# A change to a kernel

A Trainium2 kernel in raw Bass. Each change is traced through the code before it is run; then its result is given, and at the end why.

## The inputs

The reference program's inputs, by name, type and shape:

~~~text
x: float32 [2, 256, 256]
ctx_1024: float32 [2, 4096, 256]
mask_BxS2_bk0: bool [2, 4096]
mask_BxS2_ik0: int32 [2, 4096]
L0_xattn_Wq: float32 [256, 256]
L0_xattn_bq: float32 [256]
L0_xattn_Wk: float32 [256, 256]
L0_xattn_bk: float32 [256]
L0_xattn_Wv: float32 [256, 256]
L0_xattn_bv: float32 [256]
L0_xattn_Wo: float32 [256, 256]
L0_xattn_bo: float32 [256]
L0_attn_scale1: float32 [256]
L0_attn_scale2: float32 [256]
L0_attn_gamma: float32 [256]
L0_attn_qkv_w: float32 [768, 256]
L0_attn_proj_w: float32 [256, 256]
L0_attn_proj_b: float32 [256]
L0_attn_conv1_w: float32 [512, 256]
L0_attn_conv1_b: float32 [512]
L0_attn_conv2_w: float32 [256, 512]
L0_attn_conv2_b: float32 [256]
L0_ffn_w1_w: float32 [1024, 256]
L0_ffn_w1_s: float32 [1024]
L0_ffn_w2_w: float32 [1024, 256]
L0_ffn_w2_s: float32 [1024]
L0_ffn_h1_w: float32 [1024, 1024]
L0_ffn_h1_s: float32 [1024]
L0_ffn_h2_w: float32 [1024, 1024]
L0_ffn_h2_s: float32 [1024]
L0_ffn_w3_w: float32 [256, 1024]
L0_ffn_w3_s: float32 [256]
L1_xattn_Wq: float32 [256, 256]
L1_xattn_bq: float32 [256]
L1_xattn_Wk: float32 [256, 256]
L1_xattn_bk: float32 [256]
L1_xattn_Wv: float32 [256, 256]
L1_xattn_bv: float32 [256]
L1_attn_Wq: float32 [256, 256]
L1_attn_Wk: float32 [256, 256]
L1_attn_Wv: float32 [256, 256]
L1_attn_gamma: float32 [1]
L1_ffn_gate_w: float32 [8, 256]
L1_ffn_w_gate: float32 [8, 128, 256]
L1_ffn_w_up: float32 [8, 128, 256]
L1_ffn_w_down: float32 [8, 256, 128]
L2_xattn_Wq: float32 [256, 256]
L2_xattn_bq: float32 [256]
L2_xattn_Wk: float32 [256, 256]
L2_xattn_bk: float32 [256]
L2_xattn_Wv: float32 [256, 256]
L2_xattn_bv: float32 [256]
L2_attn_W_k: float32 [256, 256]
L2_attn_W_v: float32 [256, 256]
L2_attn_W_o: float32 [256, 256]
L2_ffn_router_w: float32 [256, 8]
L2_ffn_router_b: float32 [8]
L2_ffn_routed_w1: float32 [8, 256, 128]
L2_ffn_routed_w3: float32 [8, 256, 128]
L2_ffn_routed_w2: float32 [8, 128, 256]
L2_ffn_shared_w1: float32 [2, 256, 128]
L2_ffn_shared_w3: float32 [2, 256, 128]
L2_ffn_shared_w2: float32 [2, 128, 256]
L3_xattn_q_w: float32 [256, 256]
L3_xattn_q_b: float32 [256]
L3_xattn_k_w: float32 [256, 256]
L3_xattn_k_b: float32 [256]
L3_xattn_v_w: float32 [256, 256]
L3_xattn_v_b: float32 [256]
L3_attn_Wq: float32 [256, 256]
L3_attn_Wk: float32 [256, 256]
L3_attn_Wv: float32 [512, 256]
L3_attn_Wg: float32 [512, 256]
L3_attn_Wo: float32 [256, 512]
L3_attn_gnorm_w: float32 [128]
L3_ffn_wq: float32 [256, 256]
L3_ffn_bq: float32 [256]
L3_ffn_wk: float32 [256, 256]
L3_ffn_bk: float32 [256]
L3_ffn_wv: float32 [256, 256]
L3_ffn_bv: float32 [256]
L3_ffn_wo: float32 [256, 256]
L3_ffn_bo: float32 [256]
L3_ffn_ln1_g: float32 [256]
L3_ffn_ln1_b: float32 [256]
L3_ffn_ln2_g: float32 [256]
L3_ffn_ln2_b: float32 [256]
L3_ffn_wr: float32 [256, 8]
L3_ffn_w1: float32 [8, 256, 1024]
L3_ffn_b1: float32 [8, 1024]
L3_ffn_w2: float32 [8, 1024, 256]
L3_ffn_b2: float32 [8, 256]
~~~

## The kernel

This version passes the check below. Parts that the changes do not touch are left out, as marked.

~~~python
import itertools
from contextlib import ExitStack
import numpy as np
import concourse.bass as bass
from concourse import mybir
ALU = mybir.AluOpType
ACT = mybir.ActivationFunctionType
F32 = mybir.dt.float32
BF16 = mybir.dt.bfloat16
U8 = mybir.dt.uint8
I32 = mybir.dt.int32
AX = mybir.AxisListType.X
T = 512
KEYS = 4096
BIG = float(2 ** 30)
MINUS2 = float(np.array([0xBF80BF80], np.uint32).view(np.float32)[0])
PACK = {
    "c": [("ident", 128), ("triu", 128), ("iota8", 32), ("ones", 128)],
    "s0": [("Wq", 512), ("Wk", 512), ("Wv", 512), ("Wo", 512), ("bq", 2), ("bk", 2), ("bv", 2), ("bo", 256)],
    "s1": [("qkv", 1536), ("proj", 512), ("conv1", 1024), ("conv2", 1024), ("s1", 2), ("s2", 2),
           ("gamma", 256), ("pb", 256), ("c1b", 4), ("c2b", 256), ("bd16", 128)],
    "s2": [("w1", 2048), ("w2", 2048), ("w3", 2048), ("w1s", 8), ("w2s", 8), ("h1s", 8), ("h2s", 8), ("w3s", 256)],
    "s2h": [(f"h{i}", 1024) for i in range(16)],
# ... lines 24 to 27 left out
    "s7": [("Wkp", 1024), ("Wk", 512), ("Wvp", 1024), ("Wo", 1024), ("bd32", 128), ("nsel", 128),
           ("dsel", 128), ("rows", 4)],
# ... lines 30 to 34 left out
    "s11": [("Wq", 1024), ("Wk", 1024), ("Wv", 512), ("Wo", 1024), ("bq", 4), ("bk", 4), ("bv", 256), ("bo", 256),
            ("g1", 2), ("b1n", 2), ("g2", 2), ("b2n", 2), ("wr", 16), ("b1", 64), ("b2", 256), ("dsel", 128),
# ... lines 37 to 39 left out
def places():
    at, where, span = 0, {}, {}
    for stage, entries in PACK.items():
        start = at
        for name, cols in entries:
            where[stage, name] = (at - start, cols)
            at += cols
        span[stage] = (start, at - start)
    return where, span, at
WHERE, SPAN, TOTAL = places()
class Silent:
    def then_inc(self, *a):
        return self
    def op(self, *a, **k):
        return self
    wait_ge = dma_start = matmul = transpose = activation = copy = mul = op
    tensor_scalar = tensor_tensor = tensor_copy = tensor_reduce = reciprocal = op
    memset = bn_stats = bn_aggr = scalar_tensor_tensor = op
class Program:
    def __init__(self, name, e, semaphore, at):
        self.name, self.e, self.semaphore, self.at = name, e, semaphore, at
        self.count, self.seen, self.latest = {}, {}, None
    def inc(self, what, *point, by=1):
        what = f"{self.name}_{what}"
        self.count[what] = self.count.get(what, 0) + by
# ... lines 65 to 70 stand in the diff
        self.at["end", self.name, stage] = self.latest
    def wait_ge(self, *points):
        need = {}
        for p in points:
            if p is None:
                continue
            what, value = self.at.get(p, (None, 0))
            assert what or type(self.e) is Silent, p
            if value > max(self.seen.get(what, 0), need.get(what, 0)):
                need[what] = value
        for what, value in need.items():
            self.seen[what] = value
            self.e.wait_ge(self.semaphore(what), value)
    def wait_last(self):
        what, value = self.latest
# ... lines 86 to 88 left out
class Banks:
    def __init__(self, has):
        self.has, self.busy, self.rings = has, {}, []
    def ring(self, *slots):
        self.rings.append(Ring(self, slots))
        return self.rings[-1]
# ... lines 95 to 100 left out
class Ring:
    def __init__(self, banks, slots):
        self.banks, self.slots, self.i = banks, slots, 0
    def take(self, use, *gone):
        slot = self.slots[self.i % len(self.slots)]
        self.i += 1
        before = [p for b in slot for p in self.banks.busy.get(b, ())]
        for b in slot:
            self.banks.busy[b] = gone
        assert self.banks.has.setdefault(use, slot) == slot, use
        return slot[0], before
def mm(te, o, pairs, first=True, final=True):
    n = len(pairs)
    for k, (l, r) in enumerate(pairs):
        last = te.matmul(o, l, r, start=first and k == 0, stop=final and k == n - 1, skip_group_check=True)
    return last
def mat(a, kt):
    return a.rearrange("p (k o) -> p k o", k=kt)
def tok(i):
    return slice(i * 128, i * 128 + 128)
def up8(a):
    return a.unsqueeze(2).to_broadcast([128, 4, 8])
def perceiver(nc, pack, x_in, ctx_n, ctx_t, mask0, mask1, rows9, out):
    with ExitStack() as ctx:
        def sb(name, shape, dt=F32):
            return ctx.enter_context(nc.sbuf_tensor(name, shape, dt))
        PS = ctx.enter_context(nc.psum_tensor("PS", [128, 8, 512], F32))
# ... lines 128 to 130 left out
        H = sb("H", [128, 4, 256])
        HT = sb("HT", [128, 2, 512])
        CST = sb("CST", [128, SPAN["c"][1]])
        SM = sb("SM", [128, 1200])
        AR = sb("AR", [128, 15640])
        CNf = CN[:].rearrange("p a b -> p (a b)")
        CTf = CT[:].rearrange("p a b -> p (a b)")
        Hf = H[:].rearrange("p a b -> p (a b)")
        named, at, has = {}, {}, {}
# ... lines 140 to 143 left out
        def view(base, off, *shape):
            n = int(np.prod(shape))
            a = base[:, off:off + n]
            if len(shape) == 2:
                a = a.rearrange("p (a b) -> p a b", b=shape[1])
            if len(shape) == 3:
                a = a.rearrange("p (a b c) -> p a b c", b=shape[1], c=shape[2])
            if len(shape) == 4:
                a = a.rearrange("p (a b c d) -> p a b c d", b=shape[1], c=shape[2], d=shape[3])
            return a
# ... lines 154 to 156 left out
        def sm(*shape):
            n = int(np.prod(shape))
            a = view(SM, sm_at[0], *shape)
            sm_at[0] += n
            assert sm_at[0] < 1150
            return a
        def placed(stage, base, off, first=None, end=None):
            names = [name for name, _ in PACK[stage]]
            a = names.index(first) if first else 0
            b = names.index(end) if end else len(names)
            lo = WHERE[stage, names[a]][0]
            hi = WHERE[stage, names[b]][0] if b < len(names) else SPAN[stage][1]
# ... lines 169 to 172 left out
            start = SPAN[stage][0]
            return got, (base[:, off:off + hi - lo], pack[:, start + lo:start + hi])
# ... lines 175 to 178 left out
        banks = Banks(has)
        PB = banks.ring((0,), (1,), (2,), (3,), (4,), (5,))
        def bank(*use):
            return PS[:, banks.of(*use)[0], :]
        KEEP = CST[:, 0:256].bitcast(BF16)
        def keep_pe(pe, n, *name, b=None):
# ... lines 185 to 187 left out
            for _ in range(n):
# ... lines 189 to 196 left out
        def warm(ac, func):
            ac.wait_ge(("one",), ("warmed", warmed[0] - 1) if warmed[0] else None)
            ac.e.activation(one, one, func).then_inc(*ac.inc("warm", "warmed", warmed[0]))
            warmed[0] += 1
        def end_act(ac, stage):
            warm(ac, ACT.Sqrt)
            ac.end(stage)
        def norm_dve(dv, s, src, dst, mv, rs, *points, name="h", scale=1.0, eps=1e-5):
            ve = dv.e
            dv.wait_ge(*points)
            ve.tensor_scalar(rs, mv[:, :, 1], scale, eps, ALU.mult, ALU.add).then_inc(*dv.inc("norm", name + "_var", s))
            dv.wait_ge((name + "_var", s))
            ve.reciprocal(rs, rs).then_inc(*dv.inc("norm", name + "_inv", s))
            for i in range(4):
                dv.wait_ge((name + "_rs", s))
                ve.tensor_scalar(dst[:, i, :], src[:, i, :], mv[:, i, 0:1], rs[:, i:i + 1], ALU.subtract,
                                 ALU.mult).then_inc(*dv.inc("norm", name, s, i))
        def stats_dve(dv, s, src, st, mv, i, name, *points):
            dv.wait_ge(*points)
            dv.e.bn_stats(st[:, i, :], src[:, i, :]).then_inc(*dv.inc("norm", name + "_st", s, i))
            dv.wait_ge((name + "_st", s, i))
            dv.e.bn_aggr(mv[:, i, :], st[:, i, :]).then_inc(*dv.inc("norm", name + "_mv", s, i))
        def norm_act(ac, s, rs, name="h"):
# ... lines 220 to 225 left out
        def rms_act(ac, s, name, src, junk, ss, rs, *points):
            for i in range(4):
                ac.wait_ge(*points[i])
                ac.e.activation(junk[:, i, :], src[:, i, :], ACT.Square, accum_out=ss[:, i:i + 1]).then_inc(
# ... lines 230 to 232 left out
        def rms_dve(dv, s, name, src, dst, ss, rs):
# ... lines 234 to 238 left out
            for i in range(4):
                dv.wait_ge((name + "_rs", s))
                ve.tensor_scalar(dst[:, i, :], src[:, i, :], rs[:, i:i + 1], None, ALU.mult).then_inc(
                    *dv.inc("norm", name, s, i))
        def turn_pe(pe, s, name, src, rows, gone):
            for i in range(4):
                b, before = PB.take((name, s, i), *gone(i))
                pe.wait_ge(*before, (rows, s, i), ("cst",))
                pe.e.transpose(PS[:, b, 0:128], src[:, i, 0:128], ident)
                pe.e.transpose(PS[:, b, 128:256], src[:, i, 128:256], ident).then_inc(
                    *pe.inc("turned", name + "_ps", s, i))
        def turn_out(pr, s, name, dst, which):
            for i in range(which, 4, 2):
                pr.wait_ge((name + "_ps", s, i))
                copy = pr.e.copy if which else pr.e.tensor_copy
                copy(dst[:, :, tok(i)], bank(name, s, i)[:, 0:256].rearrange("p (k t) -> p k t", k=2)).then_inc(
# ... lines 255 to 257 left out
        def add_row_pool(pl, s, row, *points):
            for i in range(4):
                pl.wait_ge(*points)
                pl.e.tensor_tensor(X[:, i, :], X[:, i, :], row, ALU.add).then_inc(*pl.inc("row", "row", s, i))
        def add_x_dve(dv, s, i, use, *points):
            dv.wait_ge(*points)
# ... lines 264 to 292 left out
        def job_halves(kind, n):
            if kind == "k":
                b2, m, c = KEY_JOBS[n]
                s0 = b2 * KEYS + c * 512
# ... lines 297 to 300 left out
        def job_half_pe(pe, ring, kind, n, half):
            cols, pairs, first, final = job_halves(kind, n)[half]
# ... lines 303 to 314 left out
        def job_act(ac, kind, n):
# ... lines 316 to 321 left out
            else:
# ... lines 323 to 325 left out
                ac.e.copy(v[:, :, :, 0:16], ps.rearrange("p (y h r) -> p y h r", y=2, r=16)).then_inc(
# ... lines 327 to 330 left out
        def job_pool(pl, kind, n):
# ... lines 332 to 338 left out
            ge.tensor_tensor(r, r, p[:, 0, :], ALU.subtract).then_inc(*pl.inc("split", "rest", 9, n))
# ... lines 340 to 342 left out
            ge.tensor_tensor(p[:, 2, :], r, p[:, 1, :], ALU.subtract).then_inc(*pl.inc("split", "p2", 9, n))
# ... lines 344 to 351 left out
        def jobs_pool(pl, place, *points):
            for kind, n in JOBS[place]:
                if kind == "k":
                    pl.wait_ge(*points)
                job_pool(pl, kind, n)
        def job_sp(sp, kind, n):
            if kind == "k":
                b2, m, c = KEY_JOBS[n]
                sp.wait_ge(("p2", 9, n))
                sp.e.dma_start(kd9[:, b2, m * 128:m * 128 + 128, c * 512:c * 512 + 512].rearrange("s p t -> p s t"),
                               KP9[n % 2]).then_inc(*sp.lands(f"k_out{n % 2}", "stored", kind, n))
# ... lines 363 to 375 left out
        def begin_act(ac, s, rs, name="h"):
# ... lines 377 to 414 left out
        def xattn(s, W, scale, places, masked):
# ... lines 416 to 421 left out
            OT, CX = HT, Hf.rearrange("p (k t) -> p k t", k=2)
# ... lines 423 to 427 left out
            def pe_part(pe):
# ... lines 429 to 471 left out
                src, Wf, ready = OT, Wv, [("ot", s, i) for i in range(4)]
                if project:
# ... lines 474 to 478 left out
                    src, Wf, ready = CX, mat(W["Wo"], 2), [("cx", s, m) for m in range(2)]
                for i in range(4):
                    b, before = PB.take(("y", s, i), ("x", s, i))
                    pe.wait_ge(*before, *ready)
                    mm(te, PS[:, b, 0:256], [(src[:, kt, tok(i)], Wf[:, kt, :]) for kt in range(2)]).then_inc(
# ... lines 484 to 554 left out
            def act_part(ac):
                ae = ac.e
# ... lines 557 to 564 left out
                for m in range(2):
                    ac.wait_ge(("q2_ps", s, m), ("qt", s, 0), ("qt", s, 1))
                    ae.copy(QN[:, m, :], bank("q2", s, m)).then_inc(*ac.inc("proj", "qn", s, m))
                for what, i, c in xattn_steps():
# ... lines 569 to 572 left out
                    if what == "exps":
                        o = S[i % 2][:, c * 1024:c * 1024 + 1024]
                        ac.wait_ge(("nb", s, i))
                        ae.activation(o, o, ACT.Exp, bias=nb[:, i:i + 1], accum_out=rs[:, i, c:c + 1]).then_inc(
                            *ac.inc("exp", "e", s, i, c))
                    if what == "turn" and c % 2 == 1:
                        ac.wait_ge(("pt_ps", s, i, c), mix_before(i, c), ("q2_ps", s, 1))
                        ae.copy(PT[(i * 8 + c) % 4], bank("pt", s, i, c)).then_inc(*ac.inc("turn", "pt", s, i, c))
# ... lines 581 to 599 left out
        def sync_0(sp):
            se = sp.e
            se.dma_start(*cst_load).then_inc(*sp.lands("cst", "cst"))
            se.dma_start(X[:], x_in.rearrange("b (i p) d -> p (b i) d", p=128)).then_inc(*sp.lands("x_in", "x_in"))
            se.dma_start(*w0_load).then_inc(*sp.lands("w0", "w", 0))
            for b in range(2):
                se.dma_start(MW[b], mask0[b:b + 1, :].partition_broadcast(128)).then_inc(*sp.lands(f"mu{b}", "mu", b))
                for q in range(4 * b, 4 * b + 4):
                    se.dma_start(CT[:, :, q * 1024:q * 1024 + 1024], ctx_t[:, :, q * 1024:q * 1024 + 1024]).then_inc(
# ... lines 609 to 611 left out
            se.dma_start(*w9_load).then_inc(*sp.lands("w9", "w", 9))
            se.dma_start(MI9.rearrange("p (b t) -> p b t", b=2), mask1.rearrange("b (p t) -> p b t", p=128)).then_inc(
# ... lines 614 to 616 left out
            se.dma_start(*qkv_load).then_inc(*sp.lands("w1", "w", 1))
            sp.wait_ge(("bound", 1, 7))
            se.dma_start(*s1_load).then_inc(*sp.lands("w1b", "wb", 1))
# ... lines 620 to 641 left out
        w1 = [("w", 1), ("wb", 1)]
        bm = [(b, m) for b in range(2) for m in range(2)]
        def pe_1(pe):
# ... lines 645 to 649 left out
            for m in range(2):
                b, before = PB.take(("q", 1, m), ("qsq", 1, m))
                pe.wait_ge(*before, *zt, *w1)
# ... lines 653 to 666 left out
            for b2, m in bm:
                q = QF1[:, m, b2 * 256:b2 * 256 + 256]
                b, before = PB.take(("at", 1, b2, m), ("at", 1, b2, m))
                pe.wait_ge(*before, ("km", 1, b2, m), ("ks", 1, b2, m), ("q", 1, 0), ("q", 1, 1))
# ... lines 671 to 674 left out
            for i in range(4):
# ... lines 676 to 678 left out
                pe.wait_ge(*before, ("at", 1, i // 2, 0), ("at", 1, i // 2, 1))
# ... lines 680 to 695 left out
        def dve_1(dv):
            ve = dv.e
            after(dv, 1)
            norm_dve(dv, 1, X, Z1, xmv, s1_rs[1], *x_norm(1), name="z", scale=256.0, eps=0.0)
            def scaled(name, col):
                for i in range(4):
                    for kt in range(2):
                        dv.wait_ge((name + "_ps", 1, i), *w1)
# ... lines 704 to 710 left out
            for b2, m in bm:
# ... lines 712 to 718 left out
                ve.tensor_scalar(KS1[:, b2, m, :], W1["bd16"], c, None, ALU.mult).then_inc(
                    *dv.inc("mixed", "ks", 1, b2, m))
            for b2, m in bm:
                ps, t = bank("at", 1, b2, m), tmp1[:, b2, m * 256:m * 256 + 256]
# ... lines 723 to 727 left out
                ve.tensor_tensor(OT1[:, m, b2 * 256:b2 * 256 + 256], ps[:, 0:256], t, ALU.mult).then_inc(
                    *dv.inc("mixed", "at", 1, b2, m))
# ... lines 730 to 734 left out
                ve.tensor_tensor(y, y, HB1[:, i, :], ALU.add).then_inc(*dv.inc("proj", "yh", 1, i))
# ... lines 736 to 746 left out
        def act_1(ac):
            ae = ac.e
            begin_act(ac, 1, s1_rs[1], "z")
            norm_act(ac, 1, s1_rs[0])
            warm(ac, ACT.Exp)
            jobs_act(ac, JOBS["t1"])
            for m in range(2):
                ac.wait_ge(("q_ps", 1, m))
                ae.activation(QF1[:, m, :], bank("q", 1, m), ACT.Square).then_inc(*ac.inc("square", "qsq", 1, m))
                ac.wait_ge(("qsq", 1, m))
                ae.activation(QF1[:, m, :], QF1[:, m, :], ACT.Exp, scale=-0.5).then_inc(*ac.inc("exp", "q", 1, m))
            for i in range(4):
                ac.wait_ge(("kv_ps", 1, i))
                ae.activation(KV1[:, i, 0:256], bank("kv", 1, i)[:, 0:256], ACT.Square).then_inc(
                    *ac.inc("square", "ksq", 1, i))
                ac.wait_ge(("ksq", 1, i))
                ae.activation(KV1[:, i, 0:256], KV1[:, i, 0:256], ACT.Exp, scale=-0.5).then_inc(*ac.inc("exp", "k", 1, i))
            warm(ac, ACT.Sqrt)
# ... lines 765 to 767 left out
            warm(ac, ACT.Gelu)
            jobs_act(ac, JOBS["t1b"])
            for m in range(4):
                ac.wait_ge(("hd_ps", 1, m), *[("at", 1, b2, m2) for b2, m2 in bm])
                ae.activation(HD1[:, m, :], bank("hd", 1, m), ACT.Gelu, bias=W1["c1b"][:, m:m + 1]).then_inc(
                    *ac.inc("gelu", "hd", 1, m))
            end_act(ac, 1)
        def pool_1(pl):
            ge = pl.e
            pl.wait_ge(*w1)
            ge.tensor_tensor(W1["pb"], W1["pb"], W1["gamma"], ALU.mult).then_inc(*pl.inc("row", "pbg", 1))
            ge.tensor_tensor(W1["c2b"], W1["c2b"], W1["gamma"], ALU.mult).then_inc(*pl.inc("row", "c2g", 1))
            for i in range(4):
                pl.wait_ge(("h", 1, i), ("pbg", 1))
                ge.tensor_tensor(HB1[:, i, :], H[:, i, :], W1["pb"], ALU.add).then_inc(*pl.inc("row", "hb", 1, i))
            jobs_pool(pl, "b1", *[("zt", 1, i, 1) for i in range(4)])
            jobs_pool(pl, "t1")
            for i in range(4):
                pl.wait_ge(("yh", 1, i), *[("z2", 1, j) for j in range(4)])
                ge.tensor_tensor(Y1[:, i, :], Y1[:, i, :], X[:, i, :], ALU.add).then_inc(*pl.inc("row", "xy", 1, i))
            for i in range(4):
                pl.wait_ge(("xy", 1, i), ("c2g", 1))
                ge.tensor_tensor(Y1[:, i, :], Y1[:, i, :], W1["c2b"], ALU.add).then_inc(*pl.inc("row", "xyb", 1, i))
            jobs_pool(pl, "t1b")
# ... lines 792 to 809 stand in the diff
                    *pe.inc("proj", "g_ps", 2, m))
                b, before = PB.take(("u", 2, m), ("h0", 2, m))
# ... lines 812 to 830 stand in the diff
            ve = dv.e
# ... lines 832 to 842 stand in the diff
                    *dv.inc("proj", "y", 2, i))
                dv.wait_ge(("y", 2, i))
                ve.tensor_tensor(X[:, i, :], X[:, i, :], H[:, i, :], ALU.add).then_inc(*dv.inc("x", "x", 2, i))
                x_done(dv, 2, i, ("x", 2, i))
            dv.end(2)
        def act_2(ac):
            ae = ac.e
            begin_act(ac, 2, s2_rs)
# ... lines 851 to 868 stand in the diff
            pl.end(2)
        W3, w3_load = placed("s3", AR, 4096)
        def sync_2(sp):
            se = sp.e
# ... lines 873 to 893 stand in the diff
        def sync_3(sp):
            jobs_sp(sp, "b3", "t3")
            load_context(sp, 3, 1)
            sp.wait_ge(("pt_ps", 3, 2, 7))
            sp.e.dma_start(*w4_load).then_inc(*sp.lands("w4", "w", 4))
            load_context(sp, 6, 0)
        sm_begin()
        s4_rs = sm(4)
        FT4, GT4 = view(AR, 0, 2, 512), view(AR, 1024, 2, 512)
        HV4 = view(AR, 2048, 4, 256)
        P4, PT4 = view(AR, 3072, 4, 256), view(AR, 4096, 4, 256)
        mx4, nb4, sum4, ri4 = sm(4), sm(4), sm(4), sm(4)
        fg4 = [("f", 0), ("f", 1), ("g", 0), ("g", 1)]
        def pe_4(pe):
# ... lines 908 to 911 left out
            for n, m in fg4:
                w = mat(W4["Wq" if n == "f" else "Wk"], 2)
# ... lines 914 to 917 left out
            for i in range(4):
                b, before = PB.take(("v", 4, i), ("v", 4, i))
                pe.wait_ge(*before)
                mm(te, PS[:, b, 0:256], [(HT[:, kt, tok(i)], mat(W4["Wv"], 2)[:, kt, :]) for kt in range(2)]).then_inc(
# ... lines 922 to 934 left out
        def evict_4(pr, which):
            copy = pr.e.copy if which else pr.e.tensor_copy
            for n, m in fg4[which::2]:
                pr.wait_ge((n + "_ps", 4, m))
                copy((FT4 if n == "f" else GT4)[:, m, :], bank(n, 4, m)).then_inc(*pr.inc("proj", n, 4, m))
            for i in range(which, 4, 2):
                pr.wait_ge(("v_ps", 4, i))
                copy(HV4[:, i, :], bank("v", 4, i)[:, 0:256]).then_inc(*pr.inc("proj", "v", 4, i))
        def turned_4(pr, which):
            copy = pr.e.copy if which else pr.e.tensor_copy
            for i in range(which, 4, 2):
                pr.wait_ge(("pt_ps", 4, i))
                copy(PT4[:, i, :], bank("pt", 4, i)[:, 0:256]).then_inc(*pr.inc("turn", "pt", 4, i))
# ... lines 948 to 971 left out
        def act_4(ac):
            begin_act(ac, 4, s4_rs)
            warm(ac, ACT.Exp)
# ... lines 975 to 990 left out
        def sync_4(sp):
            after(sp, 4)
            sp.e.dma_start(*w5_load).then_inc(*sp.lands("w5", "w", 5))
            jobs_sp(sp, "b4", "t4")
        def first_of_max_dve(dv, s, name, src, top, w, m, oh, *points):
            ve = dv.e
            dv.wait_ge(*points)
            ve.tensor_reduce(top, src, AX, ALU.max).then_inc(*dv.inc("route", name + "_top", s))
            dv.wait_ge((name + "_top", s))
            ve.tensor_tensor(w, src, up8(top), ALU.is_equal).then_inc(*dv.inc("route", name + "_eq", s))
# ... lines 1001 to 1013 left out
        def logits_dve(dv, s, lg, row=None):
# ... lines 1015 to 1027 left out
        def rows8_dve(dv, s, dst):
            dv.wait_ge(("rt_ps", s))
            dv.e.tensor_copy(dst, PS[0:8, banks.of("rt", s)[0], :]).then_inc(*dv.inc("route", "rt", s))
        ACC = [PS[:, 6 + i // 2, (i % 2) * 256:(i % 2) * 256 + 256] for i in range(4)]
        def experts(s, W, n, n_gated, R, RT, work, gate_first):
# ... lines 1033 to 1071 left out
            def dve_part(dv):
                ve = dv.e
                rows8_dve(dv, s, RT)
                for e in range(n):
                    g, h, rb = GB[e % 2], HB[e % 3], RB[e % 2]
                    h_free = ("down", s, e - 3) if e > 2 else None
                    if gate_first:
                        dv.wait_ge(("g_ps", s, e), ("rb", s, e), gate_gone(e - 2) if e > 1 else None)
                        ve.tensor_tensor(g, bank("g", s, e), rb, ALU.mult).then_inc(*dv.inc("expert", "g", s, e))
                        dv.wait_ge(("u_ps", s, e), h_free)
# ... lines 1082 to 1084 left out
                    else:
                        dv.wait_ge(("u_ps", s, e), ("g", s, e), h_free)
# ... lines 1087 to 1096 left out
            def act_part(ac):
                ae = ac.e
                for e in range(n):
                    g, rb = GB[e % 2], RB[e % 2]
                    if e < n_gated:
                        ac.wait_ge(("rb_ps", s, e), row_gone(e - 2) if e > 1 else None)
                        ae.copy(rb, bank("rb", s, e)).then_inc(*ac.inc("expert", "rb", s, e))
                    if gate_first:
                        ac.wait_ge(("g", s, e))
                        ae.activation(g, g, ACT.Silu).then_inc(*ac.inc("expert", "silu", s, e))
                    else:
                        ac.wait_ge(("g_ps", s, e), gate_gone(e - 2) if e > 1 else None)
                        ae.activation(g, bank("g", s, e), ACT.Silu).then_inc(*ac.inc("expert", "g", s, e))
# ... lines 1110 to 1112 left out
        lg5, top5, eq5, m5, oh5 = sm(4, 8), sm(4), sm(4, 8), sm(4), sm(4, 8)
# ... lines 1114 to 1147 left out
        def sync_5(sp):
            after(sp, 5)
            sp.e.dma_start(*w6_load).then_inc(*sp.lands("w6", "w", 6))
# ... lines 1151 to 1153 left out
        def sync_6(sp):
# ... lines 1155 to 1157 left out
            sp.e.dma_start(*w7_load).then_inc(*sp.lands("w7", "w", 7))
        ROWS = (0, 0, 0, 1, 1, 2)
        COLS = (0, 1, 2, 0, 1, 0)
        def split_r_dve(dv, key, x, r, bias, scale, *points):
            dv.wait_ge(*points)
            dv.e.tensor_scalar(r, x, bias, scale, ALU.add, ALU.mult).then_inc(*dv.inc("split", "r", *key))
        def split_p0_act(ac, key, p, r, *points):
            ac.wait_ge(("r", *key), *points)
            ac.e.copy(p, r).then_inc(*ac.inc("split", "p0", *key))
        def split_d_dve(dv, key, p, r):
            dv.wait_ge(("p0", *key))
            dv.e.tensor_tensor(r, r, p, ALU.subtract).then_inc(*dv.inc("split", "rest", *key))
        def split_p1_act(ac, key, p, r):
            ac.wait_ge(("rest", *key))
            ac.e.copy(p, r).then_inc(*ac.inc("split", "p1", *key))
        def split_p2_pool(pl, key, p, r, p1):
            pl.wait_ge(("p1", *key))
            pl.wait_last()
            pl.e.tensor_tensor(p, r, p1, ALU.subtract).then_inc(*pl.inc("split", "p2", *key))
# ... lines 1177 to 1198 left out
        def attention(s, QP, KP, VP, CTX, PT, RC, dsel, scale, ready, out, extra=(None, None), free=None):
# ... lines 1200 to 1246 left out
            def act_part(ac):
                for what, u in attention_steps():
                    b2, g, cols = of_unit(u)
                    if what == "score":
                        for y in range(2):
                            b = banks.of("st", s, u, y)[0]
                            ac.wait_ge(("st_ps", s, u), ("mix", s, u - R) if u >= R else None)
                            ac.e.activation(PT[u % R][:, 2 * y:2 * y + 2, :], PS[:, b:b + 2, :], ACT.Exp,
                                            scale=scale).then_inc(*ac.inc("exp", "e", s, u, y))
# ... lines 1256 to 1274 left out
        def values_dve(dv, s, VP, row=None):
# ... lines 1276 to 1279 left out
                    dv.e.tensor_copy(by_head(VP[:, n, :]), p).then_inc(*dv.inc("proj", "v", s, n))
# ... lines 1281 to 1378 left out
        def sync_7(sp):
            se = sp.e
# ... lines 1381 to 1455 left out
        M_ROWS = [slice(64 * e, 64 * e + 49) for e in range(2)]
        R_ROWS = [slice(64 * e, 64 * e + 50) for e in range(2)]
# ... lines 1458 to 1467 left out
        AHEAD = 10
# ... lines 1469 to 1524 left out
        def pe_9(pe):
# ... lines 1526 to 1531 left out
            def best(g, e, b, y):
                b2, pr, _ = of_pair(g // 8)
# ... lines 1534 to 1537 left out
            def score_bank(p, s, e):
                ring = SR9 if 8 * p + s // 2 + AHEAD < 128 else LR9
# ... lines 1540 to 1542 left out
            def score(p, s, e, b, z, rest):
                _, pr, cols = of_pair(p)
                rows, keys = (R_ROWS[e], KR_9[p % 3]) if rest else (M_ROWS[e], KM9[p % 4])
# ... lines 1546 to 1548 left out
            def best_beside(g, e, p, s):
                b, bs = best_bank(g, e), score_bank(p, s, 1 - e)
                for y in range(2):
                    z = best(g, e, b, y)
                    score(p, s, 1 - e, bs, y, 0)
                    last = score(p, s, 1 - e, bs, y, 1)
# ... lines 1555 to 1601 left out
            for what, n, k in pair_steps():
# ... lines 1603 to 1617 left out
                if what == "mix":
                    p, s = n // 16, n % 16
                    b2, pr, _ = of_pair(p)
# ... lines 1621 to 1627 left out
        def dve_9(dv):
# ... lines 1629 to 1650 left out
            def turn_rows(p):
                _, pr, cols = of_pair(p)
# ... lines 1653 to 1655 left out
                    ve.tensor_copy(QQ9[r, pr, 1, cols], bank("rows", p)[:, 0:128].bitcast(BF16)[r, :]).then_inc(
                        *dv.inc("turn", "mrow", 9, p))
# ... lines 1658 to 1661 left out
            for what, n, k in itertools.chain(start_steps(), pair_steps()):
# ... lines 1663 to 1670 left out
                if what == "finish":
                    b2, pr, _ = of_pair(n)
# ... lines 1673 to 1686 left out
        def act_9(ac):
            ae = ac.e
# ... lines 1689 to 1746 left out
        def fetch_m(sp, p, *points):
            b2, pr, _ = of_pair(p)
# ... lines 1749 to 1758 left out
        def fetch_r(sp, p, *points):
            b2, pr, _ = of_pair(p)
# ... lines 1761 to 1770 left out
        def sync_9(sp):
            se = sp.e
# ... lines 1773 to 1916 left out
        def turned_out_10(pr, which):
            copy = pr.e.copy if which else pr.e.tensor_copy
# ... lines 1919 to 1922 left out
        def act_10(ac):
            ae = ac.e
# ... lines 1925 to 1956 left out
        ER = [view(CTf, 0, 4096), view(CTf, 8192, 4096), view(AR, 11100, 4096), view(CTf, 4096, 4096)]
        def load_expert(sp, e, *points):
            s0 = SPAN["s11e"][0] + e * 4096
# ... lines 1960 to 1994 left out
        B11 = banks.ring((0, 1, 2, 3), (4, 5, 6, 7))
# ... lines 1996 to 2018 left out
        def pe_11(pe):
# ... lines 2020 to 2062 left out
            for n in range(7):
                first = n + 1 if n < 3 else 4 if n == 3 else n + 1
# ... lines 2065 to 2067 left out
            for what, e in expert_steps():
# ... lines 2069 to 2089 left out
                if what == "hidden":
                    w1 = mat(ER[e % 4][:, 0:2048], 2)
# ... lines 2092 to 2097 left out
                if what == "result":
                    w2 = mat(ER[e % 4][:, 2048:4096], 8)
# ... lines 2100 to 2255 left out
        def act_11(ac):
            ae = ac.e
# ... lines 2258 to 2270 left out
            for i in (1, 3):
                for kt in range(2):
                    ac.wait_ge(("ht_ps", "11b", i))
                    ae.activation(HT[:, kt, tok(i)], bank("ht", "11b", i)[:, tok(kt)], ACT.Identity,
                                  scale=W11["g2"][:, kt:kt + 1], bias=W11["b2n"][:, kt:kt + 1]).then_inc(
# ... lines 2276 to 2278 left out
            for what, e in expert_steps():
                p = e % 2
                if what == "dispatch":
                    for kt in range(2):
                        ac.wait_ge(("bt_ps", e), ("hh_ps", e - 2, 1) if e > 1 else ("y_ps", 11, 3))
                        ae.activation(BT11[p][:, kt, :], bank("bt", e)[:, tok(kt)], ACT.Identity,
                                      scale=W11["g2"][:, kt:kt + 1], bias=W11["b2n"][:, kt:kt + 1]).then_inc(
# ... lines 2286 to 2310 left out
        def sync_11(sp):
            se = sp.e
# ... lines 2313 to 2395 left out
        def _(eng):
            sync_program(Program("sp", eng, semaphore, at))
        @block.tensor
        def _(eng):
            tensor_program(Program("pe", eng, semaphore, at))
        @block.vector
        def _(eng):
            vector_program(Program("dve", eng, semaphore, at))
        @block.scalar
        def _(eng):
            scalar_program(Program("act", eng, semaphore, at))
        @block.gpsimd
        def _(eng):
# ... lines 2409 to 2470 left out
def _pack(a):
# ... lines 2472 to 2520 left out
    b2 = np.zeros((128, 256), np.float32)
# ... lines 2522 to 2529 left out
    for stage, entries in PACK.items():
        for name, cols in entries:
            o, _ = WHERE[stage, name]
# ... lines 2533 to 2562 left out
~~~

## The check

Each version is built for the chip and then run in the instruction-level simulator with its race detector on. The run must end, and the outputs must be finite and agree with the reference within bounds. A version can fail by a data race, a semaphore race, a deadlock, NaN or inf, wrong values, a read of memory that it has not written, or a refusal by the build. The simulator fills memory that was never written with NaN and refuses most reads of bytes that still belong to an earlier tile.

## Change 1, to the kernel above

~~~diff
--- before.py
+++ after.py
@@ -65,6 +65,10 @@
         assert self.at.get(point, (what,))[0] == what, point
         self.latest = self.at[point] = (what, self.count[what])
         return self.semaphore(what), by
+    def marks(self, what, points):
+        for p in points:
+            made = self.inc(what, *p, by=int(p == points[0]))
+        return made[0], 1
     def lands(self, what, *point):
         return self.inc(what, *point, by=16)
     def end(self, stage):
@@ -792,18 +796,33 @@
             pl.end(1)
         sm_begin()
         s2_rs = sm(4)
+        WS5, WS2 = sm(4, 128), sm(4, 128)
+        WS1 = view(HT[:].rearrange("p a b -> p (a b)"), 0, 4, 128)
         W2 = {}
         for name, cols in PACK["s2"]:
             W2[name] = AR[:, 8192 + WHERE["s2", name][0]:8192 + WHERE["s2", name][0] + cols]
-        hA2, hB2 = view(AR, 0, 8, 512), view(AR, 4096, 8, 512)
-        w12, w22, w32 = mat(W2["w1"], 2), mat(W2["w2"], 2), mat(W2["w3"], 8)
-        HW2 = [Hf.rearrange("p (a b) -> p a b", b=128)] + [view(AR, 8192 + 1024 * k, 8, 128) for k in range(4)]
+        hA2, hB2 = view(AR, 0, 8, 512), view(AR, 8192, 8, 512)
+        w12, w22, w32 = mat(W2["w1"], 2), mat(W2["w2"], 2), view(AR, 6144, 8, 256)
+        HW2 = [[view(AR, at + 512 * k, 4, 128) for k in range(4)] for at in (6144, 4096)]
+        RS1, RS6, RS7 = view(Hf, 0, 4, 256), view(AR, 12288, 4, 256), view(AR, 13312, 4, 256)
+        UP2 = (0, 4, 1, 5, 2, 6, 3, 7)
+        ST2 = banks.ring(*[(k,) for k in range(8)])
+        def half(l, j):
+            return slice(256 * (j ^ l), 256 * (j ^ l) + 256)
+        def quarters(l, a, k0=0, k1=4):
+            return [a[:, 4 * i + k0:4 * i + k1, half(l, j)] for i in range(2) for j in range(2)]
+        def places_2(l, m):
+            return [(hB2, hA2)[l][:, m + 4 * i, half(l, j)] for i in range(2) for j in range(2)]
+        def rows_2(l, part, ks=range(4)):
+            if l == 0:
+                return [("h0", 2, k + 4 * (part > 20)) for k in ks]
+            return [("h1", {11: 12, 12: 11, 21: 22, 22: 21}[part], k) for k in ks]
         def pe_2(pe):
             te = pe.e
             begin_pe(pe, 2)
             turn_all(pe, 2, "ht", H, "h")
             jobs_pe(pe, "t2")
-            for m in range(8):
+            for m in UP2:
                 b, before = PB.take(("g", 2, m), ("g", 2, m))
                 pe.wait_ge(*before, *ht_all(2), ("w12", m // 2))
                 mm(te, PS[:, b, :], [(w12[:, kt, tok(m)], HT[:, kt, :]) for kt in range(2)]).then_inc(
@@ -812,19 +831,35 @@
                 pe.wait_ge(*before)
                 mm(te, PS[:, b, :], [(w22[:, kt, tok(m)], HT[:, kt, :]) for kt in range(2)]).then_inc(
                     *pe.inc("proj", "u_ps", 2, m))
-            src, dst = hA2, hB2
+            def product(b, weights, rows, first, final):
+                return mm(te, PS[:, b, 0:256], [(weights[:, k, :], rows[:, k, :]) for k in range(4)], first, final)
             for l in range(2):
-                for m in range(8):
-                    b, before = PB.take(("l", 2, l, m), (f"h{l + 1}", 2, m))
-                    pe.wait_ge(*before, ("hw", l * 8 + m), *[(f"h{l}", 2, k) for k in range(8)])
-                    w = HW2[(l * 8 + m) % 5]
-                    mm(te, PS[:, b, :], [(w[:, kt, :], src[:, kt, :]) for kt in range(8)]).then_inc(
-                        *pe.inc("proj", "l_ps", 2, l, m))
-                src, dst = dst, src
+                B11, B12, B21, B22 = quarters(l, (hA2, hB2)[l])
+                for m in range(4):
+                    A11, A12, A21, A22 = HW2[m % 2]
+                    b5, before = ST2.take(("m5", l, m), (f"h{l + 1}", 12, m), ("u", l, m))
+                    pe.wait_ge(*before, ("ws5", l, m), *rows_2(l, 22))
+                    product(b5, WS5, B22, True, False).then_inc(*pe.inc("proj", "m5_ps", l, m))
+                    b2, before = ST2.take(("m2", l, m), (f"h{l + 1}", 21, m), ("t", l, m))
+                    pe.wait_ge(*before, ("ws2", l, m), *rows_2(l, 11))
+                    product(b2, WS2, B11, True, False).then_inc(*pe.inc("proj", "m2_ps", l, m))
+                    b1, before = ST2.take(("m1", l, m), ("c22", l, m))
+                    pe.wait_ge(*before, ("ws1", l, m), *[("rs1", l, k) for k in range(4)])
+                    product(b1, WS1, RS1, True, False).then_inc(*pe.inc("proj", "m1_ps", l, m))
+                    pe.wait_ge(("m25", l, m), *[("rs4", l, k) for k in range(4)])
+                    product(b2, A22, B21, False, True).then_inc(*pe.inc("proj", "c21_ps", l, m))
+                    pe.wait_ge(("m5", l, m), *[("rs3", l, k) for k in range(4)])
+                    product(b5, A11, B12, False, True).then_inc(*pe.inc("proj", "c12_ps", l, m))
+                    pe.wait_ge(("m1", l, m), ("ws6", l, m), *[("rs6", l, k) for k in range(4)])
+                    product(b1, A21, RS6, False, True).then_inc(*pe.inc("proj", "c22_ps", l, m))
+                    b7, before = ST2.take(("m7", l, m), ("c11", l, m))
+                    pe.wait_ge(*before, ("ws7", l, m), *[("rs7", l, k) for k in range(4)])
+                    product(b7, A12, RS7, True, True).then_inc(*pe.inc("proj", "m7_ps", l, m))
             for i in range(4):
                 b, before = PB.take(("y", 2, i), ("y", 2, i))
-                pe.wait_ge(*before, ("w3", 2), *[("h2", 2, k) for k in range(8)])
-                mm(te, PS[:, b, 0:256], [(src[:, m, tok(i)], w32[:, m, :]) for m in range(8)]).then_inc(
+                pe.wait_ge(*before, ("w3", 2), *[("h2", part, k) for part in ((12, 22), (11, 21))[i // 2]
+                                                 for k in range(4)])
+                mm(te, PS[:, b, 0:256], [(hA2[:, m, tok(i)], w32[:, m, :]) for m in range(8)]).then_inc(
                     *pe.inc("proj", "y_ps", 2, i))
             pe.end(2)
         def dve_2(dv):
@@ -832,11 +867,100 @@
             after(dv, 2)
             norm_dve(dv, 2, X, H, xmv, s2_rs, *x_norm(2))
             turn_out(dv, 2, "ht", HT, 0)
-            for m in range(8):
+            def weights_52(l, m):
+                A11, A12, A21, A22 = HW2[m % 2]
+                l0, m0 = (l, m - 1) if m else (0, 3)
+                dv.wait_ge(("hw", l, m, 0), ("m5_ps", l0, m0) if l or m else None)
+                ve.tensor_tensor(WS5, A11, A12, ALU.add).then_inc(*dv.inc("weights", "ws5", l, m))
+                dv.wait_ge(("hw", l, m, 1), ("m2_ps", l0, m0) if l or m else None)
+                ve.tensor_tensor(WS2, A21, A22, ALU.add).then_inc(*dv.inc("weights", "ws2", l, m))
+            def weights_1(l, m):
+                A11, A12, A21, A22 = HW2[m % 2]
+                l0, m0 = (l, m - 1) if m else (0, 3)
+                dv.wait_ge(("hw", l, m, 0), ("hw", l, m, 1), ("m1_ps", l0, m0) if l or m else ("u_ps", 2, 7))
+                ve.tensor_tensor(WS1, A11, A22, ALU.add).then_inc(*dv.inc("weights", "ws1", l, m))
+            def weights_67(l, m):
+                A11, A12, A21, A22 = HW2[m % 2]
+                dv.wait_ge(("ws5", l, m), ("ws2", l, m))
+                ve.tensor_tensor(A21, A21, A11, ALU.subtract).then_inc(*dv.inc("weights", "ws6", l, m))
+                ve.tensor_tensor(A12, A12, A22, ALU.subtract).then_inc(*dv.inc("weights", "ws7", l, m))
+            def sums_1(l, k0, k1):
+                B11, _, _, B22 = quarters(l, (hA2, hB2)[l], k0, k1)
+                dv.wait_ge(*rows_2(l, 11, range(k0, k1)), *rows_2(l, 22, range(k0, k1)), ("m1_ps", 0, 3) if l else None)
+                ve.tensor_tensor(RS1[:, k0:k1, :], B11, B22, ALU.add).then_inc(
+                    *dv.marks("rows", [("rs1", l, k) for k in range(k0, k1)]))
+            def sums_67(l, k0, k1):
+                B11, B12, B21, B22 = quarters(l, (hA2, hB2)[l], k0, k1)
+                dv.wait_ge(*[p for part in (11, 12) for p in rows_2(l, part, range(k0, k1))],
+                           ("c22_ps", 0, 3) if l else None)
+                ve.tensor_tensor(RS6[:, k0:k1, :], B11, B12, ALU.add).then_inc(
+                    *dv.marks("rows", [("rs6", l, k) for k in range(k0, k1)]))
+                dv.wait_ge(*[p for part in (21, 22) for p in rows_2(l, part, range(k0, k1))],
+                           ("m7_ps", 0, 3) if l else None)
+                ve.tensor_tensor(RS7[:, k0:k1, :], B21, B22, ALU.add).then_inc(
+                    *dv.marks("rows", [("rs7", l, k) for k in range(k0, k1)]))
+            def difference_4(l, k0, k1):
+                B11, _, B21, _ = quarters(l, (hA2, hB2)[l], k0, k1)
+                dv.wait_ge(("rs7", l, k0))
+                ve.tensor_tensor(B21, B21, B11, ALU.subtract).then_inc(
+                    *dv.marks("rows", [("rs4", l, k) for k in range(k0, k1)]))
+            def difference_3(l, k0, k1):
+                _, B12, _, B22 = quarters(l, (hA2, hB2)[l], k0, k1)
+                dv.wait_ge(("rs6", l, k0))
+                ve.tensor_tensor(B12, B12, B22, ALU.subtract).then_inc(
+                    *dv.marks("rows", [("rs3", l, k) for k in range(k0, k1)]))
+            for m in UP2:
                 dv.wait_ge(("g", 2, m), ("u_ps", 2, m), ("w2s", 2))
                 ve.scalar_tensor_tensor(out=hA2[:, m, :], in0=bank("u", 2, m), scalar=W2["w2s"][:, m:m + 1],
-                                        in1=hB2[:, m, :], op0=ALU.mult, op1=ALU.mult).then_inc(
+                                        in1=hA2[:, m, :], op0=ALU.mult, op1=ALU.mult).then_inc(
                     *dv.inc("proj", "h0", 2, m))
+                if m >= 4:
+                    sums_1(0, m - 4, m - 3)
+                    sums_67(0, m - 4, m - 3)
+                    difference_4(0, m - 4, m - 3)
+                    difference_3(0, m - 4, m - 3)
+                if m == 6:
+                    weights_52(0, 0)
+                    weights_67(0, 0)
+            weights_1(0, 0)
+            for l in range(2):
+                for m in range(4):
+                    last = l == 1 and m == 3
+                    c11, c12, c21, c22 = places_2(l, m)
+                    if l == 1 and m == 0:
+                        sums_67(1, 0, 3)
+                        difference_4(1, 0, 3)
+                    dv.wait_ge(("m2_ps", l, m), ("m5", l, m))
+                    ve.tensor_tensor(c12, bank("m2", l, m)[:, 0:256], c12, ALU.add).then_inc(
+                        *dv.inc("hidden", "m25", l, m))
+                    if l == 1 and m == 0:
+                        sums_67(1, 3, 4)
+                        difference_4(1, 3, 4)
+                        difference_3(1, 3, 4)
+                        difference_3(1, 0, 3)
+                    dv.wait_ge(("m1_ps", l, m), ("m25", l, m))
+                    ve.tensor_tensor(c11, bank("m1", l, m)[:, 0:256], c12, ALU.subtract).then_inc(
+                        *dv.inc("hidden", "m1", l, m))
+                    dv.wait_ge(("c21_ps", l, m), ("m1", l, m))
+                    ve.tensor_tensor(c11, bank("m2", l, m)[:, 0:256], c11, ALU.add).then_inc(
+                        *dv.inc("hidden", "t", l, m))
+                    if not last:
+                        weights_52(*((l, m + 1) if m < 3 else (1, 0)))
+                    dv.wait_ge(("c12_ps", l, m))
+                    ve.tensor_tensor(c22, bank("m5", l, m)[:, 0:256], c12, ALU.subtract).then_inc(
+                        *dv.inc("hidden", "u", l, m))
+                    if not last:
+                        weights_1(*((l, m + 1) if m < 3 else (1, 0)))
+                    dv.wait_ge(("c22_ps", l, m), ("u", l, m))
+                    ve.tensor_tensor(c22, bank("m1", l, m)[:, 0:256], c22, ALU.add).then_inc(
+                        *dv.inc("hidden", "c22", l, m))
+                    if l == 0 and m == 3:
+                        sums_1(1, 0, 4)
+                    if not last:
+                        weights_67(*((l, m + 1) if m < 3 else (1, 0)))
+                    dv.wait_ge(("m7_ps", l, m), ("t", l, m))
+                    ve.tensor_tensor(c11, bank("m7", l, m)[:, 0:256], c11, ALU.add).then_inc(
+                        *dv.inc("hidden", "c11", l, m))
             for i in range(4):
                 dv.wait_ge(("y_ps", 2, i))
                 ve.tensor_tensor(H[:, i, :], bank("y", 2, i)[:, 0:256], W2["w3s"], ALU.mult).then_inc(
@@ -851,18 +975,29 @@
             warm(ac, ACT.Silu)
             turn_out(ac, 2, "ht", HT, 1)
             jobs_act(ac, JOBS["t2"])
-            for m in range(8):
+            for m in UP2:
                 ac.wait_ge(("g_ps", 2, m), ("w2s", 2))
-                ae.activation(hB2[:, m, :], bank("g", 2, m), ACT.Silu, scale=W2["w1s"][:, m:m + 1]).then_inc(
+                ae.activation(hA2[:, m, :], bank("g", 2, m), ACT.Silu, scale=W2["w1s"][:, m:m + 1]).then_inc(
                     *ac.inc("gelu", "g", 2, m))
-            dst = hB2
+            warm(ac, ACT.Gelu)
             for l in range(2):
-                for m in range(8):
-                    ac.wait_ge(("l_ps", 2, l, m), *[(f"h{l}", 2, k) for k in range(8)])
-                    ae.activation(dst[:, m, :], bank("l", 2, l, m), ACT.Gelu,
-                                  scale=W2["h1s" if l == 0 else "h2s"][:, m:m + 1]).then_inc(
-                        *ac.inc("gelu", f"h{l + 1}", 2, m))
-                dst = hA2
+                for m in range(4):
+                    c11, c12, c21, c22 = places_2(l, m)
+                    scale = W2["h1s" if l == 0 else "h2s"]
+                    ac.wait_ge(("m5_ps", l, m))
+                    ae.copy(c12, bank("m5", l, m)[:, 0:256]).then_inc(*ac.inc("gelu", "m5", l, m))
+                    ac.wait_ge(("c21_ps", l, m), ("t", l, m))
+                    ae.activation(c21, bank("m2", l, m)[:, 0:256], ACT.Gelu, scale=scale[:, m + 4:m + 5]).then_inc(
+                        *ac.inc("gelu", f"h{l + 1}", 21, m))
+                    ac.wait_ge(("c12_ps", l, m), ("u", l, m))
+                    ae.activation(c12, bank("m5", l, m)[:, 0:256], ACT.Gelu, scale=scale[:, m:m + 1]).then_inc(
+                        *ac.inc("gelu", f"h{l + 1}", 12, m))
+                    ac.wait_ge(("c22", l, m))
+                    ae.activation(c22, c22, ACT.Gelu, scale=scale[:, m + 4:m + 5]).then_inc(
+                        *ac.inc("gelu", f"h{l + 1}", 22, m))
+                    ac.wait_ge(("c11", l, m))
+                    ae.activation(c11, c11, ACT.Gelu, scale=scale[:, m:m + 1]).then_inc(
+                        *ac.inc("gelu", f"h{l + 1}", 11, m))
             end_act(ac, 2)
         def pool_2(pl):
             jobs_pool(pl, "b2", *ht_all(2))
@@ -873,21 +1008,24 @@
             s0 = SPAN["s2"][0]
             after(sp, 2)
             src, dst = pack[:, s0:s0 + 4096].rearrange("p (a b) -> p a b", a=4), view(AR, 8192, 4, 1024)
-            for q in range(4):
+            for q in (0, 2, 1, 3):
                 se.dma_start(dst[:, :, 256 * q:256 * q + 256], src[:, :, 256 * q:256 * q + 256]).then_inc(
                     *sp.lands(f"w12_{q}", "w12", q))
                 if q == 0:
                     se.dma_start(AR[:, 14336:8192 + SPAN["s2"][1]], pack[:, s0 + 6144:s0 + SPAN["s2"][1]]).then_inc(
                         *sp.lands("w2s", "w2s", 2))
-            se.dma_start(AR[:, 12288:14336], pack[:, s0 + 4096:s0 + 6144]).then_inc(*sp.lands("w23", "w3", 2))
             jobs_sp(sp, "b2", "t2")
-            for n in range(16):
-                sp.wait_ge(("ht_ps", 2, 3) if n == 0 else ("u_ps", 2, 7) if n < 5 else
-                           ("l_ps", 2, (n - 5) // 8, (n - 5) % 8))
-                s0 = SPAN["s2h"][0] + n * 1024
-                se.dma_start(HW2[n % 5].rearrange("p a b -> p (a b)"), pack[:, s0:s0 + 1024]).then_inc(
-                    *sp.lands(f"hw{n % 5}", "hw", n))
-            sp.wait_ge(("l_ps", 2, 1, 7))
+            for n in range(8):
+                l, m = n // 4, n % 4
+                if n > 1:
+                    sp.wait_ge(("m7_ps", (n - 2) // 4, (n - 2) % 4))
+                for i in range(2):
+                    at = SPAN["s2h"][0] + (8 * l + m + 4 * i) * 1024
+                    se.dma_start(AR[:, (6144, 4096)[m % 2] + 1024 * i:(6144, 4096)[m % 2] + 1024 * i + 1024],
+                                 pack[:, at:at + 1024]).then_inc(*sp.lands(f"hw{m % 2}{i}", "hw", l, m, i))
+            sp.wait_ge(("m7_ps", 1, 2))
+            se.dma_start(AR[:, 6144:8192], pack[:, s0 + 4096:s0 + 6144]).then_inc(*sp.lands("w23", "w3", 2))
+            sp.wait_ge(("m7_ps", 1, 3))
             se.dma_start(*w3_load).then_inc(*sp.lands("w3", "w", 3))
         xattn_3 = xattn(3, W3, 1.0, (5906, 10002, 0), False)
         W4, w4_load = placed("s4", AR, 5906)
~~~

### Trace

1. The hunks, in order.
- `marks`: registers several points on one semaphore, with a single increment.
- Allocation: `WS5` and `WS2` go in SM, `WS1` in HT, `RS1` in H, `RS6`/`RS7` in AR 12288 and 13312. `hB2` moves to 8192, `w32` to 6144, and two weight slots sit at 6144 and 4096. `ST2` is a ring over all eight PSUM banks.
- `pe_2`: new m order, then seven products per m in place of one eight-step sum.
- `dve_2`: weight sums, row sums, in-place differences, combination.
- `act_2`: gate goes to `hA2`, M5 is copied, four half-width Gelus follow.
- `sync_2`: load order, slot loads in pairs, `w3` late.

2. Is the algebra right? Bank b5 holds M5, then adds A11(B12-B22), giving C12. Bank b2 holds M2, then adds A22(B21-B11), giving C21. Bank b1 holds M1, then adds (A21-A11)(B11+B12). Bank b7 holds (A12-A22)(B21+B22).
DVE: `c12` = M2+M5; `c11` = M1-M2-M5; adding C21 gives M1+M4-M5; `c22` = C12-(M2+M5) = M3-M2; adding M1+M6 gives C22; `c11` plus M7 gives C11. All four identities hold.

3. Do the quarters agree across the layers? `half(l, j)` uses j^l. At l=0, c12 lands in `hB2` columns 256:512. At l=1, B11 is rows 0..3 of columns 256:512, which is c12 of layer 0, and `rows_2` maps 11 to 12 and 22 to 21. Layer 1 writes c12 to columns 0:256 of `hA2`. The y product for i=0,1 waits on parts (12, 22), for i=2,3 on (11, 21), which match those columns.

4. Weight slots. For n = 8l+m+4i, a block of 1024 is 8 k-tiles of 128. Block m goes to base+0 and block m+4 to base+1024. Views at 512k give A11, A12, A21, A22. For m=0 the base is 6144, for m=1 it is 4096. Load n=2 waits `("m7_ps", 0, 0)`, the last read of that slot. `ws1`, `ws6` and `ws7` were awaited by PE before that. Load n=4 waits m7 of (0,2), and n=7 waits m7 of (1,1). Each semaphore `hw{m%2}{i}` has one load in flight. The local name `at` in `sync_2` and the comprehension's `at` leave the outer dict alone.

5. AR bytes in columns: `hA2` 0..4096, slots 4096..8192, `hB2` 8192..12288 over w1/w2, RS6 12288..13312, RS7 to 14336, scales 14336..14624. First write to `hB2` is the ACT copy after `("m5_ps", 0, 0)`. PE matmuls complete in program order, as the Trainium skill's page "TensorE: Matmul & The Clock Gate" states, so all g and u reads of w1/w2 are over. `w3` goes to 6144 after m7 of (1,2), the last user of that slot. The next stage's load at 4096 waits m7 of (1,3).

6. The first two slot loads lost their explicit wait. Are those bytes free? `after(sp, 2)` precedes them and nothing printed in stage 2 uses 4096..8192 before them. The body of `after` and the job buffers are left out; nothing printed shows a conflict.

7. WS1 over HT: `weights_1(0, 0)` waits `("u_ps", 2, 7)`, and 7 is last in `UP2`, so no projection still reads HT. Later writes wait the previous `m1_ps`. RS1 over H: `sums_1(0, 0, 1)` runs after DVE has waited `u_ps`, which follows the transposes of H. The layer 1 write waits `("m1_ps", 0, 3)`.

8. SM: 4 + 512 + 512 = 1028, under the 1150 assert if `sm_begin` starts at 0. Its lines are left out.

9. In-place changes. `difference_4` waits rs7 before B21 is overwritten. `difference_3` waits rs6 before B12 is. PE reads B11 and B22 raw, and neither is changed. `weights_67` waits ws5 and ws2, which read the old A12 and A21; `WS1` needs only A11 and A22. In layer 1, `sums_67(1, 0, 3)` waits `c22_ps` and `m7_ps` of (0,3) before RS6 and RS7 are reused.

10. `marks`: points for k=0,1,2 get the count after one increment; the others add 0. With (l=1, k0=0, k1=3) all three carry one value and the instruction increments by 1. The totals agree.

11. PSUM. Four takes per m: m=0 banks 0..3, m=1 banks 4..7, m=2 again 0..3. The bank of M5 is released by `h` 12 and `u`, M2 by `h` 21 and `t`, M1 by c22, M7 by c11; these are the last readers. Between partial products PE waits m25 for b2, m5 for b5, m1 for b1. In its Gelus ACT reads b2 only after `("t", l, m)` and b5 only after `("u", l, m)`, so they never share a bank with DVE at once; ACT's copy of M5 comes before `u`, since PE waits `m5` before c12 and DVE waits `c12_ps`. Each `start=True` opens a group in its own bank, so no other group's written-bits are cleared. The PSUM page allows a synchronised read of a partial sum. At the end y waits every h2 part, so banks 6 and 7 are drained before later stages.

12. Could the waits form a cycle? In (0,0): DVE finishes the m loop, where `weights_52(0, 0)` needs slot 0, which SP loads without a PE wait. PE issues m5, m2, m1. ACT copies M5, DVE does m25 and m1, PE does c21, c12, c22, m7. `weights_52(0, 1)` needs load 1, not held back. In (0,3): `sums_1(1, 0, 4)` needs h1 12 and 21 at k=3; ACT needs t and u, both issued earlier, and c11 of (0,2), done. In (1,0): PE needs ws5, ws2, ws1 (issued in (0,3)) and rs1. ACT's copy follows `h1` 11 at m=3, whose c11 is already issued. PE c21 needs rs4 for k 0..3, issued before DVE waits m1_ps. In (1,3) `last` skips the weights. No cycle.

13. ACT and DVE data order: `c12` Gelu waits u, the last reader of M2+M5. `c22` waits u, the final `c11` waits t. Writes into `hA2` in layer 1 follow m5_ps of (1,0), after every layer 0 product. Every DVE operation has at most one PSUM tensor input, and SBUF operands start at partition 0.

14. Load order (0, 2, 1, 3) serves `("w12", m // 2)` for m = 0,4,1,5,2,6,3,7. `w2s` is waited by ACT and DVE at the first gate.

15. Point names such as `("u", l, m)` or `("h1", 11, m)` could clash with left-out names; printed lines show no clash. The local `B11` in `pe_2` only shadows the later ring. Float32 recombination adds small rounding, a residual risk for later routing.

16. Weighing: no fault was found. The riskiest new access is DVE writing RS6/RS7 for layer 1, closed by `("c22_ps", 0, 3) if l else None` and `("m7_ps", 0, 3)`. The remaining risk lies in SM's start and the rounding. The forecast is a pass.

Verdict before the run: it passes the check (chance of passing: 83 in 100).

### Result

The version passed the check. It also gave the right result on a Trainium2 chip.

## Why change 1 passed

A near version failed with a data race:

~~~text
PsumBankConflict: PSUM bank conflict (core 0): DVE READ(PS) and the earlier Activation READ(PS) both use PSUM bank 1, partitions 0-31, and nothing orders them: the earlier instruction is Activation instruction #97 and engine DVE is only synchronized with Activation instructions through #96.
Prior Instruction I-12181 : ACT Activation wait:S[pe_proj]>=49 out=[dt.float32@AR_set+10240:[[15640, 128], [1, 256]]] in=[dt.float32@PS_set+512:[[4096, 128], [1, 256]], 0, dt.float32@AR_set+14356:[[15640, 128], [1, 1]], 0] func=ActivationFunctionType.Gelu  update:S[act_gelu]++1
[cut]
~~~

From that version to this one (the hunks that bear on the fault; 3 others are left out):

~~~diff
--- before.py
+++ after.py
@@ -987,5 +987,5 @@
                     ac.wait_ge(("m5_ps", l, m))
                     ae.copy(c12, bank("m5", l, m)[:, 0:256]).then_inc(*ac.inc("gelu", "m5", l, m))
-                    ac.wait_ge(("c21_ps", l, m))
+                    ac.wait_ge(("c21_ps", l, m), ("t", l, m))
                     ae.activation(c21, bank("m2", l, m)[:, 0:256], ACT.Gelu, scale=scale[:, m + 4:m + 5]).then_inc(
                         *ac.inc("gelu", f"h{l + 1}", 21, m))
~~~

The easiest place to break is the bank of the M2 product. DVE reads it twice, for `m25` and for `t`, and ACT then reads it for the `c21` Gelu. In this version ACT first does `ac.wait_ge(("c21_ps", l, m), ("t", l, m))`, so the DVE read has completed.

The near version waited for `("c21_ps", l, m)` alone. Once PE finished that product, the DVE add `t` and the ACT Gelu were both released. The message names the ACT side exactly: the input at `PS_set+512` is bank 1, the second take of `ST2` at l=0, m=0. The output at `AR_set+10240` is 8192 + 4·512, which is `c21` in `hB2`, and the scale at 14356 is `h1s` column 4. The DVE instruction is not named; it is likely the `t` add.

Both accesses are reads. The rule comes from the message and from the Trainium skill's PSUM page: two different engines must not use one bank and 32-partition quadrant at the same time, reads against reads included. The other shared bank follows the same pattern: the `c12` Gelu waits for `("u", l, m)`. PE's second product into the banks of M2, M5 and M1 waits for `m25`, `m5` and `m1` in turn.

The trace in hindsight. The forecast was right. Step 11 decided it: in "ACT reads b2 only after `("t", l, m)` and b5 only after `("u", l, m)`", the first half is the very protection that the near version lacked. Step 16 ranked the layer 1 writes of RS6 and RS7 as riskiest, while the near failure lay in the bank shared by ACT and DVE.

Steps 6, 8 and 15 rested on left-out lines: the body of `after` and the job buffers, the start of `sm_begin`, and unseen point names. The pass settles them for the simulator, and shows the rounding within the check's bounds. The right result on the chip is evidence of its own.

To carry over. When a change lets both ACT and DVE read one PSUM bank, check that one reader waits for the other's completion, since a shared wait on the PE product leaves even two reads in conflict.
